# A change to a kernel

A Trainium2 kernel in raw Bass. Each change is traced through the code before it is run; then its result is given, and at the end why.

## The inputs

The reference program's inputs, by name, type and shape:

~~~text
x: float32 [32, 256, 256]
ctx_1024: float32 [32, 77, 256]
mask_1xSxS2_ff0: float32 [1, 256, 77]
g_xattn: float32 [2]
g_ffn: float32 [2]
L0_xattn_kernel_q: float32 [1, 1, 256, 256]
L0_xattn_kernel_k: float32 [1, 1, 256, 256]
L0_xattn_kernel_v: float32 [1, 1, 256, 256]
L0_xattn_bias_q: float32 [256]
L0_xattn_bias_k: float32 [256]
L0_xattn_bias_v: float32 [256]
L0_ffn_k0: bool [512, 1024]
L0_ffn_k1: bool [1024, 1024]
L0_ffn_k2: bool [1024, 256]
L0_ffn_s0: float32 []
L0_ffn_s1: float32 []
L0_ffn_s2: float32 []
L1_xattn_Wq: float32 [256, 256]
L1_xattn_Wkv: float32 [32, 256]
L1_xattn_Wc: float32 [256, 256]
L1_ffn_gate_w: float32 [256, 64]
L1_ffn_shared_gate_w: float32 [256, 1]
L1_ffn_shared_gate_up_w: float32 [256, 1024]
L1_ffn_shared_down_w: float32 [512, 256]
L1_ffn_expert_gate_up_w: float32 [64, 256, 256]
L1_ffn_expert_down_w: float32 [64, 128, 256]
~~~

## The kernel

This version passes the check below. Parts that the changes do not touch are left out, as marked.

~~~python
from contextlib import ExitStack
import numpy as np
import concourse.bass as bass
from concourse import mybir
F32 = mybir.dt.float32
F16 = mybir.dt.float16
BF16 = mybir.dt.bfloat16
I32 = mybir.dt.int32
U32 = mybir.dt.uint32
U8 = mybir.dt.uint8
ALU = mybir.AluOpType
ACT = mybir.ActivationFunctionType
AX = mybir.AxisListType.X
P = 128
NB, S, D = 32, 256, 256
S2 = 77
T2, C2 = S // P, D // P
F = 1024
FK = F // P
# ... lines 20 to 25 stand in the diff
NT = NB * S
XR = D + E
TW = XR + 1
# ... lines 29 to 35 stand in the diff
PARTS = [(k, h, h * S2 - k * P) for k in range(PC) for h in range(HC) if -S2 < h * S2 - k * P < P]
def parts_of(k):
    mine = [i for i, part in enumerate(PARTS) if part[0] == k]
    return slice(mine[0], mine[-1] + 1), PARTS[mine[0]][1], PARTS[mine[-1]][1]
# ... lines 40 to 45 left out
        self.sem, self.per = sem, per
    def nth(self, j, b):
        return b * self.per + j + 1
class Steps:
    def __init__(self, eng, sem, per):
        self.eng, self.sem, self.per = eng, sem, per
    def start(self, b):
        self.base, self.k = b * self.per, 0
# ... lines 54 to 57 left out
    def wait(self):
        self.eng.wait_ge(self.sem, self.base + self.k)
    def end(self):
        assert self.k == self.per, (self.k, self.per)
def build(nc, x, ctxT, maskT, g_xattn, g_ffn, wq0, wk0, wv0, bq0, bk0, bv0, k0, k1, k2, s0, s1, s2,
          wqT1, wkvT1, wcT1, gates_w, sgu_w, sdown_w, e_wts, out, table):
    es = ExitStack()
    with es:
        def sb(name, shape, dt=F32):
            return es.enter_context(nc.sbuf_tensor(name, shape, dt))
        def sem(name):
            return es.enter_context(nc.semaphore(name))
# ... lines 70 to 74 left out
        ps_lg = es.enter_context(nc.psum_tensor("ps_lg", [P, 2, 512], F32))
        ps_pt0 = es.enter_context(nc.psum_tensor("ps_pt0", [P, 512], F32))
        ps_m = es.enter_context(nc.psum_tensor("ps_m", [P, 512], F32))
        ps_tr = es.enter_context(nc.psum_tensor("ps_tr", [P, 512], F32))
        ps_yo = es.enter_context(nc.psum_tensor("ps_yo", [P, 512], F32))
        ps_pt = [ps_pt0, ps_yo]
        ps_turned = [ps_tr] * 5
        ps_eg = [ps_tr, ps_m]
        ps_row, ps_carried = ps_pt0, ps_yo
        def turned(k):
            return ps_pt[k % 2][:, 0:len(TURNED[k % 2]) * P].rearrange("p (c n) -> p c n", n=P)
        def two(ap):
            return ap[:, :].rearrange("p (a n) -> p a n", a=2)
# ... lines 88 to 99 stand in the diff
        spare = sb("spare", [P, 2])
        sc = sb("sc", [P, 16])
        G0X, F0, G1X, G1F = (sc[:, i:i + 1] for i in range(4))
        raw = sb("raw", [P, 7])
# ... lines 104 to 116 left out
        wb0, wb1, wb2 = (held[:, i:j].bitcast(F16).rearrange("p (c n) -> p c n", c=c)
                         for i, j, c in zip(places[4:7], places[5:8], (C2, FK, FK)))
        assert 8 * EW <= places[4] and 16 * EW <= places[7]
        wq_h, wq_l = sb("wq_h", [P, C2, D], F16), sb("wq_l", [P, C2, D], F16)
        wk_h, wk_l = sb("wk_h", [P, C2, D], F16), sb("wk_l", [P, C2, D], F16)
        VN = D + DH
        wv_h, wv_l = sb("wv_h", [P, C2, VN], F16), sb("wv_l", [P, C2, VN], F16)
        wkr_h, wkr_l = sb("wkr_h", [P, C2, P], F16), sb("wkr_l", [P, C2, P], F16)
        wp_h, wp_l = sb("wp_h", [P, C2, D], F16), sb("wp_l", [P, C2, D], F16)
        wc_h, wc_l = sb("wc_h", [P, C2, D], F16), sb("wc_l", [P, C2, D], F16)
# ... lines 127 to 131 left out
        mT = sb("mT", [S2, S])
        x0 = sb("x0", [P, T2, D])
        ctx = sb("ctx", [P, C2, S2])
        ctx_h, ctx_l = sb("ctx_h", [P, C2, P], F16), sb("ctx_l", [P, C2, P], F16)
        xn = [sb(f"xn{i}", [P, T2, D]) for i in range(3)]
        xt_h = [sb(f"xt{i}_h", [P, C2, S], F16) for i in range(4)]
        xt_l = [sb(f"xt{i}_l", [P, C2, S], F16) for i in range(4)]
# ... lines 139 to 143 left out
        q32 = sb("q32", [P, C2, S])
# ... lines 145 to 148 left out
        kr32 = sb("kr32", [P, S2])
        s32 = sb("s32", [S2, S])
        l32 = sb("l32", [S2, S])
        o32 = sb("o32", [P, T2, D])
        x1 = sb("x1", [P, T2, D])
        x1_kept = sb("x1_kept", [P, T2, D])
        h0_h, h0_l = sb("h0_h", [P, FK, S], F16), sb("h0_l", [P, FK, S], F16)
        h1_h, h1_l = sb("h1_h", [P, FK, S], F16), sb("h1_l", [P, FK, S], F16)
# ... lines 157 to 170 stand in the diff
        vb = sb("vb", [P, len(PARTS), 2, VW], F16)
        rmax = [sb(f"rmax{i}", [P, HC]) for i in range(2)]
        p32 = sb("p32", [P, PC * P])
        pt_h, pt_l = sb("pt_h", [P, PC, P], F16), sb("pt_l", [P, PC, P], F16)
        rden = sb("rden", [P, HC])
        att = sb("att", [P, T2, D])
        at_h, at_l = sb("at_h", [P, C2, S], F16), sb("at_l", [P, C2, S], F16)
# ... lines 178 to 180 left out
        th = sb("th", [P, IS // P, S])
        ga = sb("ga", [P, 4, S])
        ac = sb("ac", [P, SK, S])
        ac_h, ac_l = sb("ac_h", [P, SK, S], F16), sb("ac_l", [P, SK, S], F16)
# ... lines 185 to 191 left out
        chosen = sb("chosen", [P, T2, E], F16)
# ... lines 193 to 214 left out
        same = [sb(f"same{i}", [P, P]) for i in range(2)]
        moved = [sb(f"moved{i}", [P, 1]) for i in range(2)]
        consts2 = sem("consts2")
# ... lines 218 to 232 left out
        q_rdy, q_ev, s_rdy, s_ev, l_ok = sem("q_rdy"), sem("q_ev"), sem("s_rdy"), sem("s_ev"), sem("l_ok")
        sv_rdy, sv_ev, x1_ok = sem("sv_rdy"), sem("sv_ev"), sem("x1_ok")
        l0_rdy, l0_hi, l0_lo = (many(n, FK // 2) for n in ("l0_rdy", "l0_hi", "l0_lo"))
# ... lines 236 to 242 stand in the diff
        cnt_rdy, mrow_ok, vc_ok = sem("cnt_rdy"), sem("mrow_ok"), sem("vc_ok")
        lg_rdy, z_ok, p_ok = (many(n, 4) for n in ("lg_rdy", "z_ok", "p_ok"))
        pt_rdy, pt_hi_ok, pt_lo_ok = (many(n, 8) for n in ("pt_rdy", "pt_hi_ok", "pt_lo_ok"))
# ... lines 246 to 250 left out
        cp_rdy, pos_ev, slots_ok, scattered, xr_out = (sem(n) for n in ("cp_rdy", "pos_ev", "slots_ok", "scattered", "xr_out"))
# ... lines 252 to 269 left out
        def on(b):
            return not isinstance(b, int) or 0 <= b < NB
# ... lines 272 to 302 left out
        def _(sp):
            def load_split(k):
                src, dst = splits[k][:2]
                sp.dma_start(dst, src).then_inc(split_in[k], 16)
# ... lines 307 to 310 left out
            def load_x(b):
                w(sp, x1_ok, b)
                sp.dma_start(x0[:, :, :], x[bass.ds(b, 1)].rearrange("o (t p) d -> p (o t) d", p=P)).then_inc(x_in, 16)
            def load_ctx(b):
                w(sp, ctx_split, b)
                sp.dma_start(ctx[:, :, :], ctxT[bass.ds(b, 1)].rearrange("o (c p) k -> p (o c) k", p=P)).then_inc(ctx_in, 16)
            def pass_rows(b):
                sp.wait_ge(ch_ok, b + 1)
                sp.wait_ge(ln_nm[3], 2 * b + 2)
                if written(b)[0] is xs:
                    w(sp, scattered, 16 * T2 * TOPK * b)
                sp.dma_start(written(b)[0][:, :, 0:XR], xr[:, :, :]).then_inc(xr_out, 16)
            def store_x4(b):
                sp.wait_ge(x4_ok, b + 1)
                sp.dma_start(out[bass.ds(b * S, S)].rearrange("(t p) n -> p t n", p=P), x4[:, :, :]).then_inc(x4_out, 16)
# ... lines 326 to 331 left out
            for dst, src in small:
                sp.dma_start(dst, src.partition_broadcast(P)).then_inc(small_dma, 16)
            sp.dma_start(bqk[:, 0, :], bq0).then_inc(small_dma, 16)
            sp.dma_start(bqk[:, 1, :], bk0).then_inc(small_dma, 16)
            sp.dma_start(mT[:, :], maskT).then_inc(small_dma, 16)
            for k in range(3):
# ... lines 338 to 344 stand in the diff
                sp.dma_start(table[es.start * CAP:es.stop * CAP].rearrange("(e c) n -> c e n", c=CAP),
                             xg[1][:, :].unsqueeze(1).to_broadcast([P, len(es), TW])).then_inc(table_dma, 16)
            sp.wait_ge(bools_ok, 1)
            load_split(9)
            sp.wait_ge(bools_ok, 2)
# ... lines 350 to 362 left out
            with sp.Fori(3, NB - 2) as n:
# ... lines 364 to 367 left out
            def load_weights(e, u):
                w(sp, e_dn, e - XD + 1)
                sp.dma_start(ew[u][:, :, :], e_wts[bass.ds(e, 1)].rearrange("o p k n -> p (o k) n")).then_inc(e_w[u], 16)
            def load_held(i):
                sp.dma_start(held[:, i * EW:(i + 1) * EW].rearrange("p (k n) -> p k n", k=3), e_wts[i * XD + XD - 1]).then_inc(
                    held_w[i // 8], 16)
            sp.wait_ge(setup_lo, 10)
            sp.wait_ge(setup_hi, 10)
            sp.wait_ge(bools_ok, 3)
# ... lines 377 to 384 left out
            sp.wait_ge(l2_rdy, NB)
# ... lines 386 to 390 left out
            def load_rows(e, u):
                w(sp, e_wt, e - XD + 1)
                w(sp, e_aid, e - XD + 1)
                w(sp, e_same, e - XD + 1)
                sp.dma_start(xg[u][:, :], table[bass.ds(e * CAP, CAP)]).then_inc(e_x[u], 16)
# ... lines 396 to 400 left out
            sp.wait_ge(scattered, 16 * T2 * TOPK * NB)
            for e in range(XD):
                load_rows(e, e)
            each_expert(sp, load_expert, XD)
            for par in range(2):
                sp.wait_ge(e_out[par], outs(E - 2 + par, par))
        @block.gpsimd
        def _(pool):
# ... lines 409 to 435 stand in the diff
                   allow_small_or_imprecise_dtypes=True).then_inc(consts2, 1)
            g.iota(tokf[:, :], pattern=[[P, T2]], base=-S, channel_multiplier=1,
                   allow_small_or_imprecise_dtypes=True).then_inc(consts2, 1)
            g.iota(spare[:, :], pattern=[[CAP, 2]], base=NT + CAP, channel_multiplier=1,
                   allow_small_or_imprecise_dtypes=True).then_inc(consts2, 1)
            g.memset(ones16[:, :], 1.0).then_inc(consts2, 1)
            g.memset(pad_in[:, :], 0.0).then_inc(consts2, 1)
            g.memset(minushalf[:, :], -0.5).then_inc(consts2, 1)
            g.memset(carry[:, :], 0.0).then_inc(consts2, 1)
            g.memset(ctx_h[:, :, :], 0.0).then_inc(consts2, 1)
            g.memset(ctx_l[:, :, :], 0.0).then_inc(consts2, 1)
            for rows in xg:
                g.memset(rows[:, 0:XR], 0.0).then_inc(consts2, 1)
            g.memset(xg[1][:, XR:TW], float(NT)).then_inc(consts2, 1)
# ... lines 450 to 456 stand in the diff
                pool.wait_ge(ctx_in, 16 * b + 16)
                w(pool, v_rdy, b)
                w(pool, cx_ok, 2 * b)
# ... lines 460 to 462 left out
                g.tensor_tensor(ctx_l[:, :, 0:S2], ctx[:, :, :], ctx_h[:, :, 0:S2], ALU.subtract).then_inc(ctx_split, 1)
            def take_ctx(b):
# ... lines 465 to 467 left out
                g.tensor_copy(cx_h[:, :, :], ctx_h[:, :, 0:S2]).then_inc(cx_ok, 1)
                g.tensor_copy(cx_l[:, :, :], ctx_l[:, :, 0:S2]).then_inc(cx_ok, 1)
            def take_keys(b):
                pool.wait_ge(kp_ev, b + 1)
                pool.wait_ge(vp_ev, b + 1)
                w(pool, lg_rdy.sem, lg_rdy.nth(3, b - 1))
                w(pool, vc_ok, b)
                plain(1)
                g.tensor_copy(vpc[:, :], vp32[:, :]).then_inc(kr_hi, 1)
# ... lines 477 to 486 stand in the diff
                if group == "a":
                    pool.wait_ge(slots_ok, b + 1)
                    pool.wait_ge(tok_ok, b + 1)
# ... lines 490 to 498 left out
                rows, slots = written(b)
                for i in GROUPS[group]:
                    t, k = divmod(i, TOPK)
                    g.indirect_dma_start(
                        out=table, out_offset=bass.IndirectOffsetOnAxis(ap=slots[:, t, k:k + 1], axis=0),
                        in_=rows[:, t, :], in_offset=None, bounds_check=NT - 1, oob_is_err=False,
# ... lines 505 to 511 left out
            def ln_coef(i, b):
                pool.wait_ge(ln_st[i], b + 1)
                g.tensor_tensor(rs[i][:, :], nt[i][:, 0, :], minushalf[:, :], ALU.pow).then_inc(ln_root[i], 1)
                if i == 0:
                    pool.wait_ge(ln_root[i], b + 1)
                    g.tensor_tensor(nb[i][:, :], nt[i][:, 1, :], rs[i][:, :], ALU.mult).then_inc(ln_cf[i], 1)
            def ln_norm(b):
# ... lines 519 to 522 left out
                for t in range(T2):
                    last = g.tensor_scalar(xn[0][:, t, :], x0[:, t, :], rs[0][:, t:t + 1], nb[0][:, t:t + 1], ALU.mult, ALU.add)
                last.then_inc(ln_nm[0], 1)
# ... lines 526 to 577 left out
            def add_out(e, u):
# ... lines 579 to 582 left out
                g.indirect_dma_start(
                    out=out, out_offset=bass.IndirectOffsetOnAxis(ap=aid[u][:, 0:1], axis=0),
                    in_=ey[u][:, :], in_offset=None, bounds_check=NT + 3 * CAP - 1, oob_is_err=False,
                    compute_op=ALU.add).then_inc(e_out[u % 2], 16)
# ... lines 587 to 590 left out
        def _(act):
            a = nc.scalar
            def split_high(ks):
                for k in ks:
                    src, landed, hi, lo = splits[k]
                    act.wait_ge(split_in[k], 16)
                    if hi is None:
                        for h in range(HC):
                            last = a.activation(wkr_h[:, :, h * DH:(h + 1) * DH], landed, ACT.Copy, scale=WS)
                        last.then_inc(setup_hi, 1)
                    else:
                        a.activation(hi, landed, ACT.Copy, scale=WS).then_inc(setup_hi, 1)
# ... lines 603 to 609 stand in the diff
                    w(act, xr_out, 16 * b)
                for t in range(T2):
                    a.activation(dst[:, t, 0:D], src[:, t, :], ACT.Identity, bias=nb[i][:, t:t + 1],
# ... lines 613 to 616 left out
            def a_kv(b):
                act.wait_ge(kv_rdy, b + 1)
                w(act, s_rdy, b)
                w(act, handoff, b)
                for c in range(C2):
                    a.activation(kp32[:, c, :], ps_lg[:, 0, c * P:c * P + S2], ACT.Relu, bias=bqk[:, 1, c:c + 1], scale=1 / WS)
                a.activation(kr32[:, :], ps_lg[:, 0, 2 * P:2 * P + S2], ACT.Copy, scale=1 / (WS * float(np.sqrt(DH)))).then_inc(kp_ev, 1)
# ... lines 624 to 628 left out
            def a_q(b):
                act.wait_ge(q_rdy, b + 1)
                for c in range(C2):
                    ins = a.activation(q32[:, c, :], ps_lg[:, 1, c * S:(c + 1) * S], ACT.Relu, bias=bqk[:, 0, c:c + 1], scale=1 / WS)
                ins.then_inc(q_ev, 1)
            def a_s(b):
                act.wait_ge(s_rdy, b + 1)
                w(act, l_ok, b)
                a.activation(s32[:, :], ps_lg[0:S2, 0, 0:S], ACT.Relu, scale=1 / 16.0).then_inc(s_ev, 1)
            def a_sv(b):
                act.wait_ge(sv_rdy, b + 1)
                w(act, x1_ok, b)
                a.activation(o32[:, :, :], ps_lg[:, 1, :].rearrange("p (t n) -> p t n", t=T2), ACT.Relu).then_inc(sv_ev, 1)
            def b_l0(j, b):
                if j == 0:
                    w(act, l1_rdy.sem, l1_rdy.nth(3, b - 1))
                act.wait_ge(l0_rdy.sem, l0_rdy.nth(j, b))
                a.activation(h0_h[:, 2 * j:2 * j + 2, :], two(bank[j % 2]), ACT.Relu).then_inc(l0_hi.sem, 1)
            def b_l1(j, b):
                act.wait_ge(l1_rdy.sem, l1_rdy.nth(j, b))
                w(act, l2_rdy, b)
                a.activation(h1_h[:, 2 * j:2 * j + 2, :], two(bank[j % 2]), ACT.Relu).then_inc(l1_hi.sem, 1)
            def c_qp(b):
                act.wait_ge(qp_rdy, b + 1)
                a.activation(qp_h[:, :, :], two(ps_m), ACT.Copy, scale=1 / WS).then_inc(qp_hi, 1)
# ... lines 654 to 666 left out
            def c_vb(b):
                act.wait_ge(vb_rdy, b + 1)
                a.activation(vb[:, :, :, :].rearrange("p s a n -> p (s a n)"), ps_tr[:, 0:len(PARTS) * 2 * VW], ACT.Copy).then_inc(vb_ok, 1)
# ... lines 670 to 677 left out
            def d_gu(j, b):
                act.wait_ge(gu_rdy.sem, gu_rdy.nth(j, b))
                w(act, gu_ac.sem, gu_ac.nth(j, b - 1))
                a.activation(th[:, j, :], bank[j % 2][:, 0:S], ACT.Tanh, scale=0.5 / WS).then_inc(gu_th.sem, 1)
# ... lines 682 to 794 left out
            def weighted(e, u):
# ... lines 796 to 798 left out
                a.activation(ey0[u % 2][:, :], ps_lg[:, u % 2, 0:D], ACT.Copy, scale=ewt[u][:, 0:1]).then_inc(e_y0, 1)
# ... lines 800 to 820 left out
        def _(pe):
            mm = nc.tensor.matmul
# ... lines 823 to 866 left out
            def a_q(b):
                w(pe, p_ok.sem, p_ok.nth(3, b - 2))
                pe.wait_ge(tr_lo[0], b + 1)
                feature_major(ps_lg[:, 1, :].rearrange("p (a n) -> p a n", a=2), wq_h, wq_l, xt_h[0], xt_l[0]).then_inc(q_rdy, 1)
# ... lines 871 to 882 left out
            def b_l0(j, b):
                if j == 0:
                    pe.wait_ge(tr_lo[1], b + 1)
                    w(pe, gu_ac.sem, gu_ac.nth(2, b - 2))
                elif j == 1:
                    w(pe, gu_ac.sem, gu_ac.nth(3, b - 2))
                else:
                    pe.wait_ge(l0_lo.sem, l0_lo.nth(j - 2, b))
                for m in (2 * j, 2 * j + 1):
                    for k, (s_, m_) in enumerate([(wb0[:, c, m * P:(m + 1) * P], xp[:, c, :]) for xp in (xt_h[1], xt_l[1]) for c in range(C2)]):
                        ins = mm(two(bank[j % 2])[:, m % 2, :], s_, m_, start=(k == 0), stop=(k == 3))
                ins.then_inc(l0_rdy.sem, 1)
            def b_l1(m, b):
                j = m // 2
                if m % 2 == 0:
                    if j < 2:
                        pe.wait_ge(l0_lo.sem, l0_lo.nth(j + 2, b))
                        pe.wait_ge(l0_lo.sem, l0_lo.nth(3, b))
                    else:
                        pe.wait_ge(l1_lo.sem, l1_lo.nth(j - 2, b))
                for i, hp in enumerate((h0_h, h0_l)):
                    for k in range(FK):
                        ins = mm(two(bank[j % 2])[:, m % 2, :], wb1[:, k, m * P:(m + 1) * P], hp[:, k, :],
                                 start=(i == 0 and k == 0), stop=(i == 1 and k == FK - 1))
                if m % 2:
                    ins.then_inc(l1_rdy.sem, 1)
            def b_l2(t, b):
# ... lines 910 to 912 left out
                for k in range(FK):
                    if t == 0 and k == FK - 2:
                        pe.wait_ge(l1_lo.sem, l1_lo.nth(3, b))
                    for i, hp in enumerate((h1_h, h1_l)):
                        ins = mm(two(ps_yo)[:, t, :], hp[:, k, t * P:(t + 1) * P], wb2[:, k, :],
# ... lines 918 to 924 left out
            def c_am(b):
                pe.wait_ge(qp_lo, b + 1)
                pe.wait_ge(cx_ok, 2 * b + 2)
                for t in range(T2):
                    tt = slice(t * P, (t + 1) * P)
                    ins = three(ps_tr[:, t * S2:(t + 1) * S2],
                                [(qp_h[:, c, tt], qp_l[:, c, tt], cx_h[:, c, :], cx_l[:, c, :]) for c in range(C2)])
                ins.then_inc(am_rdy, 1)
            def c_cnt(b):
                pe.wait_ge(hot_ok, b + 1)
                for t in range(T2):
                    mm(ps_tr[:, 2 * P:2 * P + S2], ones16[:, :], hot[:, t, :], start=(t == 0), stop=(t == T2 - 1))
                for t in range(T2):
                    ins = mm(ps_tr[0:S2, 3 * P:3 * P + 1], hot[:, t, :], ones16[:, 0:1], start=(t == 0), stop=(t == T2 - 1))
                ins.then_inc(cnt_rdy, 1)
            def c_lg(r, b):
                t, c = divmod(r, C2)
                if r == 0:
# ... lines 943 to 956 stand in the diff
                    pe.wait_ge(p_ok.sem, p_ok.nth(k // 2, b))
                if k >= 2:
                    pe.wait_ge(pt_lo_ok.sem, pt_lo_ok.nth(k - 2, b))
# ... lines 960 to 963 left out
                for j, block in enumerate(TURNED[k % 2]):
                    ins = nc.tensor.transpose(turned(k)[:, j, :], p32[:, block * P:(block + 1) * P], ident[:, :])
                ins.then_inc(pt_rdy.sem, 1)
            def c_vb(b):
                pe.wait_ge(vc_ok, b + 1)
                for i, (k, h, at) in enumerate(PARTS):
                    ins = mm(ps_tr[:, i * 2 * VW:(i + 1) * 2 * VW], wide[:, P - at:2 * P - at], vc2[:, :, :].rearrange("p a n -> p (a n)"),
                             start=True, stop=True)
                ins.then_inc(vb_rdy, 1)
            def c_av(r, b):
# ... lines 974 to 979 left out
                for k in range(PC):
                    mine, h0, h1 = parts_of(k)
                    for half, pt in enumerate((pt_h, pt_h, pt_l)):
# ... lines 983 to 992 left out
            def token_major(dst, xh, xl, wh, wl, kk):
                for t in range(T2):
                    tt = slice(t * P, (t + 1) * P)
# ... lines 996 to 1035 left out
            def d_dn(t, b):
                w(pe, x2_ok, b + 2 if not isinstance(b, int) else min(b + 2, NB))
                tt = slice(t * P, (t + 1) * P)
                for k in range(SK):
                    if t == 0:
                        pe.wait_ge(ac_lo.sem, ac_lo.nth(k, b))
                    ins = three(two(ps_yo)[:, t, :], [(ac_h[:, k, tt], ac_l[:, k, tt], dn_h[:, k, :], dn_l[:, k, :])],
# ... lines 1043 to 1045 left out
            def first(n):
                m, c, d = n + 1, n - 1, n - 2
                if on(n):
                    b_l0(0, n)
                if on(c):
                    c_qp(c)
                if on(n):
                    b_l0(1, n)
                    b_l0(2, n)
# ... lines 1055 to 1057 left out
                    d_dn(0, d)
                if on(n):
                    b_l0(3, n)
                if on(c):
# ... lines 1062 to 1072 stand in the diff
                    c_lg(1, c)
                    c_pt(1, c)
                if on(n):
                    b_l1(2, n)
# ... lines 1077 to 1083 left out
                if on(n):
                    b_l1(3, n)
# ... lines 1086 to 1092 left out
                if on(n):
                    b_l1(4, n)
                if on(c):
                    c_av(2, c)
                if on(n):
                    b_l1(5, n)
# ... lines 1099 to 1142 left out
            def last_batch(b):
# ... lines 1144 to 1149 left out
                d_gu(1, b)
                d_cp(b)
                d_gu(2, b)
# ... lines 1153 to 1159 stand in the diff
            body(0)
            pe.wait_ge(setup_lo, 10)
            body(1)
# ... lines 1163 to 1178 left out
            def ids_across(e, u):
                if within(e, -1) and isinstance(e, int):
                    w(pe, e_same, e - 1)
                mm(ps_row[:, 0:CAP], xg[u][:, XR:TW].to_broadcast([P, P]), ident[:, :], start=True, stop=True).then_inc(e_row, 1)
# ... lines 1183 to 1194 left out
            def down(e, u):
                pe.wait_ge(e_ac, e + 1)
                w(pe, e_y0, e - 1)
                mm(ps_lg[:, u % 2, 0:D], eac[u % 2][:, :], ew[u][:, 2, :], start=True, stop=True).then_inc(e_dn, 1)
            def carried(e, u):
                pe.wait_ge(e_same, e + 1 if within(e, 1) else e)
                pe.wait_ge(e_y, e)
                mm(ps_carried[:, 0:D], same[u % 2][:, :], ey[(u - 1) % XD][:, :], start=True, stop=True).then_inc(e_cr, 1)
# ... lines 1203 to 1217 left out
        def _(dve):
# ... lines 1219 to 1224 left out
            def split_low(ks):
                for k in ks:
                    src, landed, hi, lo = splits[k]
                    dve.wait_ge(setup_hi, k + 1)
                    if hi is None:
                        for h in range(HC):
                            hs = slice(h * DH, (h + 1) * DH)
                            last = v.scalar_tensor_tensor(wkr_l[:, :, hs], landed, WS, wkr_h[:, :, hs], ALU.mult, ALU.subtract)
                        last.then_inc(setup_lo, 1)
                    else:
                        v.scalar_tensor_tensor(lo, landed, WS, hi, ALU.mult, ALU.subtract).then_inc(setup_lo, 1)
# ... lines 1236 to 1271 left out
            def ln_sums(i, b, src, made, each=1):
# ... lines 1273 to 1275 left out
                for t in range(T2):
                    last = v.bn_stats(stats[i][:, t, :], src[:, t, :])
                ln_chain[i].did(last)
            def ln_moments(i):
# ... lines 1280 to 1282 left out
                for t in range(T2):
                    last = v.bn_aggr(mv[i][:, t, :], stats[i][:, t, :])
# ... lines 1285 to 1287 left out
                v.tensor_scalar(nt[i][:, 0, :], mv[i][:, :, 1], EPS, None, ALU.add).then_inc(ln_st[i], 1)
                ch.end()
            def ln_shift(i, b):
                dve.wait_ge(ln_root[i], b + 1)
                v.tensor_tensor(nb[i][:, :], nt[i][:, 1, :], rs[i][:, :], ALU.mult).then_inc(ln_cf[i], 1)
# ... lines 1293 to 1295 left out
            def tr_low(i, b, lo, hi):
                dve.wait_ge(tr_hi[i], b + 1)
                v.tensor_tensor(lo[:, :, :], two(ps_turned[i]), hi[:, :, :], ALU.subtract).then_inc(tr_lo[i], 1)
            def a_v(b):
                dve.wait_ge(v_rdy, b + 1)
                w(dve, vr_ev, b)
                v.scalar_tensor_tensor(v32[:, :], ps_pt0[0:S2, 0:D], 1 / WS, bv[0:S2, :], ALU.mult, ALU.add).then_inc(v_ev, 1)
            def a_l(b):
                dve.wait_ge(s_ev, b + 1)
                w(dve, sv_rdy, b)
                v.tensor_tensor(l32[:, :], s32[:, :], mT[:, :], ALU.add).then_inc(l_ok, 1)
            def a_x1(b):
# ... lines 1308 to 1310 left out
                v.scalar_tensor_tensor(x1[:, :, :], o32[:, :, :], G0X, x0[:, :, :], ALU.mult, ALU.add).then_inc(x1_ok, 1)
            def b_lo(hi, lo, hh, hl, j, b):
                dve.wait_ge(hi.sem, hi.nth(j, b))
                v.scalar_tensor_tensor(hl[:, 2 * j:2 * j + 2, :], two(bank[j % 2]), 0.0, hh[:, 2 * j:2 * j + 2, :],
                                       ALU.max, ALU.subtract).then_inc(lo.sem, 1)
            def b_l0(j, b):
                b_lo(l0_hi, l0_lo, h0_h, h0_l, j, b)
            def b_l1(j, b):
                b_lo(l1_hi, l1_lo, h1_h, h1_l, j, b)
            def b_x2(b):
                dve.wait_ge(l2_rdy, b + 1)
                dve.wait_ge(x1_copied, b + 1)
                w(dve, x3_ok, b)
                w(dve, ln_nm[2], 2 * b)
                v.scalar_tensor_tensor(x2[:, :, :], two(ps_yo), F0, x1_kept[:, :, :], ALU.mult, ALU.add).then_inc(x2_ok, 1)
# ... lines 1326 to 1331 stand in the diff
                plain(1)
                for t in range(T2):
                    last = v.max(am8[:, t, :], ps_tr[:, t * S2:(t + 1) * S2])
                cch.did(last)
                cch.wait()
                plain(2)
                for t in range(T2):
                    last = v.max_index(ami[:, t, :], am8[:, t, :], ps_tr[:, t * S2:(t + 1) * S2])
                cch.did(last)
                cch.wait()
                cch.did(v.tensor_copy(amf[:, :], ami[:, :, 0]))
                cch.wait()
                for t in range(T2):
                    last = v.tensor_scalar(hot[:, t, :], iota_k[:, :], amf[:, t:t + 1], None, ALU.is_equal)
# ... lines 1346 to 1353 stand in the diff
                v.tensor_copy(vc2[:, 0, DH:VW], cnt[:, :])
                dve.wait_ge(handoff, b + 1)
                cch.did(v.tensor_scalar(vc[:, :], vpc[:, :], cnt[:, 0:1], None, ALU.mult))
# ... lines 1357 to 1359 left out
                v.tensor_tensor(vc2[:, 1, 0:DH], vc[:, :], vc2[:, 0, 0:DH], ALU.subtract).then_inc(vc_ok, 1)
                cch.end()
            def c_max(r, b):
                dve.wait_ge(lg_rdy.sem, lg_rdy.nth(r, b))
                lg = ps_lg[:, :, 0:HB * S2].rearrange("p g (h k) -> p g h k", k=S2)
# ... lines 1365 to 1369 left out
            def c_pt(k, b):
                dve.wait_ge(pt_hi_ok.sem, pt_hi_ok.nth(k, b))
                cc = slice(TURNED[k % 2].start, TURNED[k % 2].stop)
                v.tensor_tensor(pt_l[:, cc, :], turned(k), pt_h[:, cc, :], ALU.subtract).then_inc(pt_lo_ok.sem, 1)
            def c_norm(r, b):
                t, c = divmod(r, C2)
                dve.wait_ge(av_rdy.sem, av_rdy.nth(r, b))
                av = ps_m[:, 0:HC * VW].rearrange("p (h n) -> p h n", n=VW)
                v.reciprocal(rden[:, :], av[:, :, DH]).then_inc(av_dve, 1)
                dve.wait_ge(av_dve, 5 * b + r + 2)
                v.tensor_tensor(att[:, t, c * P:(c + 1) * P].rearrange("p (h n) -> p h n", n=DH), av[:, :, 0:DH],
                                rden[:, :].unsqueeze(2).to_broadcast([P, HC, DH]), ALU.mult).then_inc(av_ev.sem, 1)
            def c_x3(b):
                dve.wait_ge(wc_rdy, b + 1)
                w(dve, x4_ok, b)
                v.scalar_tensor_tensor(x3[:, :, :], two(ps_m), G1X, x2[:, :, :], ALU.mult, ALU.add).then_inc(x3_ok, 1)
            def d_max(b):
                dve.wait_ge(rt_rdy, b + 1)
                plain(3)
                for t in range(T2):
                    last = v.max(lt8[:, t, :], ps_pt0[:, t * (E + 1):t * (E + 1) + E])
                last.then_inc(lt_ok, 1)
                dve.wait_ge(lt_ok, b + 1)
                v.tensor_scalar(ltm[:, :], lt8[:, :, 0], -1 / WS, None, ALU.mult).then_inc(rt_max, 1)
            def d_choose(b):
# ... lines 1395 to 1397 left out
                for t in range(T2):
                    last = v.max(e8[:, t, :], ex[:, t, :])
# ... lines 1400 to 1402 left out
                for t in range(T2):
                    last = v.match_replace(erp[:, t, :], e8[:, t, :], ex[:, t, :], -1.0)
# ... lines 1405 to 1411 left out
                for t in range(T2):
                    last = v.scalar_tensor_tensor(xr[:, t, D:XR], ex[:, t, :], er8[:, t:t + 1], chosen[:, t, :], ALU.mult, ALU.mult)
                last.then_inc(ch_ok, 1)
            def d_pos(b):
# ... lines 1416 to 1419 left out
                v.tensor_tensor(carry[:, :], ps_tr[:, T2 * E:(T2 + 1) * E], carry[:, :], ALU.add).then_inc(pos_ev, 1)
            def d_slots(b):
                rows, slots = written(b)
# ... lines 1423 to 1430 left out
                for t in range(T2):
                    last = v.max(v8[:, t, :], val[:, t, :])
# ... lines 1433 to 1435 left out
                v.tensor_copy(rows[:, :, XR], tokf[:, :]).then_inc(tok_ok, 1)
                v.tensor_scalar(slots[:, :, :], v8[:, :, :], -1.0, float(NT), ALU.mult, ALU.add).then_inc(slots_ok, 1)
                rch.end()
            def d_gu(j, b):
                dve.wait_ge(gu_th.sem, gu_th.nth(j, b))
                two_ = two(bank[j % 2])
                v.scalar_tensor_tensor(ga[:, j, :], th[:, j, :], 1.0, two_[:, 0, :], ALU.add, ALU.mult).then_inc(gu_dve, 1)
                dve.wait_ge(gu_dve, 4 * b + j + 1)
                v.scalar_tensor_tensor(ac[:, j, :], ga[:, j, :], 0.5 / (WS * WS), two_[:, 1, :], ALU.mult, ALU.mult).then_inc(gu_ac.sem, 1)
            def d_ac(j, b):
                dve.wait_ge(ac_hi.sem, ac_hi.nth(j, b))
                v.tensor_tensor(ac_l[:, j, :], ac[:, j, :], ac_h[:, j, :], ALU.subtract).then_inc(ac_lo.sem, 1)
            def d_x4(b):
# ... lines 1449 to 1451 left out
                v.tensor_scalar(sgc[:, :], sgt[:, :], 1.0, G1F, ALU.add, ALU.mult).then_inc(sg_ok, 1)
                dve.wait_ge(sg_ok, b + 1)
                for t in range(T2):
                    last = v.scalar_tensor_tensor(x4[:, t, :], two(ps_yo)[:, t, :], sgc[:, t:t + 1], x3[:, t, :], ALU.mult, ALU.add)
                last.then_inc(x4_ok, 1)
            def first(n):
# ... lines 1458 to 1464 left out
                if on(n):
                    b_l0(0, n)
# ... lines 1467 to 1471 left out
                if on(n):
                    b_l0(1, n)
                if on(c):
# ... lines 1475 to 1484 stand in the diff
                    c_max(0, c)
                if on(m) and on(n):
                    ln_first(m)
# ... lines 1488 to 1500 left out
                if on(n):
                    b_l1(0, n)
# ... lines 1503 to 1562 left out
            def last_batch(b):
# ... lines 1564 to 1576 left out
                d_ac(0, b)
                d_ac(1, b)
                d_gu(2, b)
                d_gu(3, b)
# ... lines 1581 to 1592 stand in the diff
            body(0)
            split_low(FOR_D)
            body(1)
            body(2)
# ... lines 1597 to 1601 left out
            def match(e, u):
                dve.wait_ge(e_row, e)
                w(dve, e_cr, e - 2)
                v.tensor_scalar(same[u % 2][:, :], ps_row[:, 0:CAP], xg[(u - 1) % XD][:, XR:TW], None, ALU.is_equal).then_inc(e_same, 1)
            def weight(e, u):
                dve.wait_ge(e_tr, e + 1)
                v.tensor_scalar(ewt[u][:, :], xg[u][:, bass.ds(D + e, 1)], sc[:, 7:8], None, ALU.mult).then_inc(e_wt, 1)
            def targets(e, u):
# ... lines 1610 to 1614 left out
                v.tensor_scalar(aid[u][:, :], moved[u % 2][:, :], spare[:, u % 2:u % 2 + 1], xg[u][:, XR:TW], ALU.mult, ALU.max).then_inc(e_aid, 1)
            def summed(e, u):
# ... lines 1617 to 1619 left out
                if within(e, -1):
                    dve.wait_ge(e_cr, e)
                    v.tensor_tensor(ey[u][:, :], ey0[u % 2][:, :], ps_carried[:, 0:D], ALU.add).then_inc(e_y, 1)
                else:
                    v.tensor_copy(ey[u][:, :], ey0[u % 2][:, :]).then_inc(e_y, 1)
            def expert(e, u):
# ... lines 1626 to 1632 left out
                v.scalar_tensor_tensor(ega[u % 2][:, :], eth[u % 2][:, :], 1.0, bank[u % 2][:, 0:P], ALU.add, ALU.mult).then_inc(e_ga, 1)
                dve.wait_ge(e_ga, e + 1)
                v.scalar_tensor_tensor(eac[u % 2][:, :], ega[u % 2][:, :], 0.5, bank[u % 2][:, P:2 * P], ALU.mult, ALU.mult).then_inc(e_ac, 1)
# ... lines 1636 to 1672 left out
~~~

## The check

Each version is built for the chip and then run in the instruction-level simulator with its race detector on. The run must end, and the outputs must be finite and agree with the reference within bounds. A version can fail by a data race, a semaphore race, a deadlock, NaN or inf, wrong values, a read of memory that it has not written, or a refusal by the build. The simulator fills memory that was never written with NaN and refuses most reads of bytes that still belong to an earlier tile.

## Change 1, to the kernel above

~~~diff
--- before.py
+++ after.py
@@ -20,6 +20,9 @@
 H, DH = 16, 16
 HC = P // DH
 HB = HC // 2
+PH = 2
+HP = HC // PH
+Q4 = P // 4
 VW = DH + 1
 E, IE, IS, CAP, TOPK = 64, 128, 512, 128, 8
 SK = IS // P
@@ -29,7 +32,7 @@
 EPS = 1e-5
 WS = 64.0
 HS = 1.0 / 32
-NEG = -1e30
+FAR = 61440.0
 XD = 4
 PC = -(-HC * S2 // P)
 TURNED = [range(0, 3), range(3, PC)]
@@ -88,12 +91,12 @@
         ident = sb("ident", [P, P])
         ones16 = sb("ones16", [P, P], F16)
         before16 = sb("before16", [P, P], F16)
-        row0 = sb("row0", [P, P], BF16)
         iota_k = sb("iota_k", [P, S2])
         wide = sb("wide", [S2, 3 * P], F16)
         ebase = sb("ebase", [P, E])
         headmask = sb("headmask", [P, HC])
         halfmask = sb("halfmask", [P, HB])
+        pairmask = sb("pairmask", [P, PH])
         pad_in = sb("pad_in", [P, 1])
         minushalf = sb("minushalf", [P, T2])
         tokf = sb("tokf", [P, T2])
@@ -157,14 +160,14 @@
         x2 = sb("x2", [P, T2, D])
         cx_h, cx_l = sb("cx_h", [P, C2, S2], F16), sb("cx_l", [P, C2, S2], F16)
         kr_h, kr_l = sb("kr_h", [P, S2], F16), sb("kr_l", [P, S2], F16)
-        kb_h, kb_l = sb("kb_h", [P, HB, S2], F16), sb("kb_l", [P, HB, S2], F16)
+        kst = sb("kst", [P, PH, S2], F16)
+        qst = sb("qst", [P, C2, HP, S], F16)
         vpc = sb("vpc", [S2, DH])
         qp_h, qp_l = sb("qp_h", [P, C2, S], F16), sb("qp_l", [P, C2, S], F16)
         am8 = sb("am8", [P, T2, 8])
         ami = sb("ami", [P, T2, 8], U32)
         amf = sb("amf", [P, T2])
         hot = sb("hot", [P, T2, S2], F16)
-        mrow = sb("mrow", [P, HB, S2], BF16)
         cnt = sb("cnt", [S2, 1])
         vc = sb("vc", [S2, DH])
         vc2 = sb("vc2", [S2, 2, VW], F16)
@@ -236,7 +239,7 @@
         l1_rdy, l1_hi, l1_lo = (many(n, FK // 2) for n in ("l1_rdy", "l1_hi", "l1_lo"))
         l2_rdy, x2_ok = sem("l2_rdy"), sem("x2_ok")
         lt_ok, sg_ok = sem("lt_ok"), sem("sg_ok")
-        cx_ok, kr_hi = sem("cx_ok"), sem("kr_hi")
+        cx_ok, kr_hi, qst_ok = sem("cx_ok"), sem("kr_hi"), sem("qst_ok")
         handoff, kb_ok, ctx_hi = sem("handoff"), sem("kb_ok"), sem("ctx_hi")
         qp_rdy, qp_hi, qp_lo = sem("qp_rdy"), sem("qp_hi"), sem("qp_lo")
         am_rdy, hot_ok, c_dve = sem("am_rdy"), sem("hot_ok"), sem("c_dve")
@@ -338,7 +341,7 @@
                 load_bools(k)
             for k in FOR_C:
                 load_split(k)
-            sp.wait_ge(consts2, 31)
+            sp.wait_ge(consts2, 29)
             for k in range(3):
                 sp.dma_start(out[NT + k * CAP:NT + (k + 1) * CAP], xg[0][:, 0:D]).then_inc(table_dma, 16)
             def clear_table(es):
@@ -409,27 +412,24 @@
             g = nc.gpsimd
             g.memset(ident[:, :], 0.0).then_inc(consts2, 1)
             g.memset(before16[:, :], 1.0).then_inc(consts2, 1)
-            g.memset(row0[:, :], 0.0).then_inc(consts2, 1)
             g.memset(headmask[:, :], 1.0).then_inc(consts2, 1)
             g.memset(wide[:, :], 0.0).then_inc(consts2, 1)
-            pool.wait_ge(consts2, 5)
+            pool.wait_ge(consts2, 4)
             g.affine_select(out=ident[:, :], in_=ident[:, :], compare_op=ALU.not_equal, fill=1.0,
                             base=0, pattern=[[-1, P]], channel_multiplier=1).then_inc(consts2, 1)
             g.affine_select(out=before16[:, :], in_=before16[:, :], compare_op=ALU.is_gt, fill=0.0,
                             base=0, pattern=[[1, P]], channel_multiplier=-1).then_inc(consts2, 1)
-            g.affine_select(out=row0[:, :], in_=row0[:, :], compare_op=ALU.not_equal, fill=1.0,
-                            base=0, pattern=[[0, P]], channel_multiplier=1).then_inc(consts2, 1)
             g.affine_select(out=headmask[:, :], in_=headmask[:, :], compare_op=ALU.is_ge, fill=0.0,
                             base=0, pattern=[[-DH, HC]], channel_multiplier=1).then_inc(consts2, 1)
             g.affine_select(out=wide[:, :], in_=wide[:, :], compare_op=ALU.not_equal, fill=1.0,
                             base=P, pattern=[[-1, 3 * P]], channel_multiplier=1).then_inc(consts2, 1)
-            pool.wait_ge(consts2, 10)
+            pool.wait_ge(consts2, 8)
             g.affine_select(out=headmask[:, :], in_=headmask[:, :], compare_op=ALU.is_gt, fill=0.0,
                             base=DH, pattern=[[DH, HC]], channel_multiplier=-1).then_inc(consts2, 1)
-            g.affine_select(out=row0[:, :], in_=row0[:, :], compare_op=ALU.not_equal, fill=1.0,
-                            base=-P // 2, pattern=[[0, P]], channel_multiplier=1).then_inc(consts2, 1)
-            pool.wait_ge(consts2, 12)
+            pool.wait_ge(consts2, 9)
             g.tensor_tensor(halfmask[:, :], headmask[:, 0:HB], headmask[:, HB:HC], ALU.add).then_inc(consts2, 1)
+            pool.wait_ge(consts2, 10)
+            g.tensor_tensor(pairmask[:, :], halfmask[:, 0:PH], halfmask[:, PH:HB], ALU.add).then_inc(consts2, 1)
             g.iota(iota_k[:, :], pattern=[[1, S2]], base=0, channel_multiplier=0,
                    allow_small_or_imprecise_dtypes=True).then_inc(consts2, 1)
             g.iota(ebase[:, :], pattern=[[-CAP, E]], base=NT, channel_multiplier=0,
@@ -450,7 +450,7 @@
             g.memset(vc2[:, :, :], 0.0).then_inc(consts2, 1)
             g.memset(p32[:, HC * S2:PC * P], 0.0).then_inc(consts2, 1)
             g.memset(pool_pad[:, :], 0.0).then_inc(consts2, 1)
-            pool.wait_ge(consts2, 31)
+            pool.wait_ge(consts2, 29)
             def plain(site):
                 return g.tensor_tensor(pool_pad[:, site:site + 1], pad_in[:, :], pad_in[:, :], ALU.mult)
             def split_ctx(b):
@@ -477,10 +477,12 @@
                 g.tensor_copy(kr_h[:, :], kr32[:, :]).then_inc(kr_hi, 1)
                 pool.wait_ge(kr_hi, 2 * b + 2)
                 g.tensor_tensor(kr_l[:, :], kr32[:, :], kr_h[:, :], ALU.subtract).then_inc(handoff, 1)
-                hm = halfmask[:, :].unsqueeze(2).to_broadcast([P, HB, S2])
                 pool.wait_ge(handoff, b + 1)
-                g.tensor_tensor(kb_h[:, :, :], kr_h[:, :].unsqueeze(1).to_broadcast([P, HB, S2]), hm, ALU.mult).then_inc(kb_ok, 1)
-                g.tensor_tensor(kb_l[:, :, :], kr_l[:, :].unsqueeze(1).to_broadcast([P, HB, S2]), hm, ALU.mult).then_inc(kb_ok, 1)
+                for rows, part in ((slice(0, 2 * Q4), kr_h), (slice(2 * Q4, 3 * Q4), kr_l)):
+                    n = rows.stop - rows.start
+                    g.tensor_tensor(kst[rows, :, :], part[rows, :].unsqueeze(1).to_broadcast([n, PH, S2]),
+                                    pairmask[rows, :].unsqueeze(2).to_broadcast([n, PH, S2]), ALU.mult).then_inc(kb_ok, 1)
+                    pool.wait_ge(kb_ok, 2 * b + (1 if part is kr_h else 2))
             GROUPS = {"a": range(0, 2), "b": range(2, 3), "c": range(3, 4), "d": range(4, 6), "e": range(6, 7), "f": range(7, 8),
                       "g": range(8, 9), "h": range(9, 10), "i": range(10, 12), "j": range(12, 14), "k": range(14, T2 * TOPK)}
             def scatter(b, group):
@@ -603,7 +605,7 @@
             split_high(FOR_A)
             act.wait_ge(small_dma, 16 * 9)
             a.activation(tg[:, :], raw[:, 0:4], ACT.Tanh).then_inc(gates_tanh, 1)
-            act.wait_ge(consts2, 31)
+            act.wait_ge(consts2, 29)
             def ln_norm(i, b, src, dst):
                 act.wait_ge(ln_cf[i], b + 1)
                 if i == 3:
@@ -943,14 +945,13 @@
                     pe.wait_ge(sv_ev, b + 2 if not isinstance(b, int) else min(b + 2, NB))
                     pe.wait_ge(kb_ok, 2 * b + 2)
                     pe.wait_ge(mrow_ok, b + 1)
+                    pe.wait_ge(qst_ok, b + 1)
                 else:
                     pe.wait_ge(p_ok.sem, p_ok.nth(r - 1, b))
                 tt = slice(t * P, (t + 1) * P)
-                for i, (keys, queries) in enumerate([(mrow, None), (kb_h, qp_h), (kb_l, qp_h), (kb_h, qp_l)]):
-                    for g_ in range(2):
-                        rows = slice(g_ * 64, (g_ + 1) * 64)
-                        ins = mm(ps_lg[:, g_, 0:HB * S2], row0[rows, :] if queries is None else queries[rows, c, tt], keys[rows, :, :],
-                                 start=(i == 0), stop=(i == 3))
+                for p in range(HP):
+                    g_, at = divmod(p, HP // 2)
+                    ins = mm(ps_lg[:, g_, at * PH * S2:(at + 1) * PH * S2], qst[:, c, p, tt], kst[:, :, :], start=True, stop=True)
                 ins.then_inc(lg_rdy.sem, 1)
             def c_pt(k, b):
                 if k % 2 == 0:
@@ -1062,11 +1063,12 @@
                     c_cnt(c)
                 if on(d):
                     d_dn(1, d)
+                if on(n):
+                    b_l1(0, n)
                 if on(c):
                     c_lg(0, c)
                     c_vb(c)
                 if on(n):
-                    b_l1(0, n)
                     b_l1(1, n)
                 if on(c):
                     c_pt(0, c)
@@ -1153,7 +1155,7 @@
                 d_gu(3, b)
                 d_dn(0, b)
                 d_dn(1, b)
-            pe.wait_ge(consts2, 31)
+            pe.wait_ge(consts2, 29)
             pe.wait_ge(setup_lo, 5)
             body(-1)
             pe.wait_ge(bools_ok, 3)
@@ -1326,6 +1328,14 @@
             def c_qp(b):
                 dve.wait_ge(qp_hi, b + 1)
                 v.scalar_tensor_tensor(qp_l[:, :, :], two(ps_m), 1 / WS, qp_h[:, :, :], ALU.mult, ALU.subtract).then_inc(qp_lo, 1)
+            def c_stack(b):
+                dve.wait_ge(qp_lo, b + 1)
+                for p in range(HP):
+                    mine = slice(p * Q4, (p + 1) * Q4)
+                    v.tensor_copy(qst[Q4:2 * Q4, :, p, :], qp_l[mine, :, :])
+                    v.tensor_copy(qst[0:Q4, :, p, :], qp_h[mine, :, :])
+                    last = v.tensor_copy(qst[2 * Q4:3 * Q4, :, p, :], qp_h[mine, :, :])
+                last.then_inc(qst_ok, 1)
             def c_argmax(b):
                 dve.wait_ge(am_rdy, b + 1)
                 cch.start(b)
@@ -1346,8 +1356,9 @@
                 last.then_inc(hot_ok, 1)
             def c_counts(b):
                 dve.wait_ge(cnt_rdy, b + 1)
-                v.tensor_scalar(mrow[:, :, :], ps_tr[:, 2 * P:2 * P + S2].unsqueeze(1).to_broadcast([P, HB, S2]),
-                                0.0, NEG, ALU.is_equal, ALU.mult).then_inc(mrow_ok, 1)
+                far = slice(3 * Q4, P)
+                v.tensor_scalar(kst[far, :, :], ps_tr[far, 2 * P:2 * P + S2].unsqueeze(1).to_broadcast([Q4, PH, S2]),
+                                0.0, -FAR, ALU.is_equal, ALU.mult).then_inc(mrow_ok, 1)
                 cch.did(v.tensor_copy(cnt[:, :], ps_tr[0:S2, 3 * P:3 * P + 1]))
                 cch.wait()
                 w(dve, vb_rdy, b)
@@ -1475,10 +1486,11 @@
                     c_argmax(c)
                 if on(n):
                     b_l0(2, n)
+                if on(n):
+                    b_l0(3, n)
                 if on(c):
                     c_counts(c)
-                if on(n):
-                    b_l0(3, n)
+                    c_stack(c)
                 if on(d):
                     d_x4(d)
                 if on(c):
@@ -1581,12 +1593,13 @@
                 d_ac(2, b)
                 d_ac(3, b)
                 d_x4(b)
+            v.memset(qst[3 * Q4:P, :, :, :], FAR)
             ln_first(0)
             split_low(FOR_A)
             fold_gates()
             from_bools(0)
             from_bools(1)
-            dve.wait_ge(consts2, 31)
+            dve.wait_ge(consts2, 29)
             body(-1)
             from_bools(2)
             split_low(FOR_C)
~~~

### Trace

1. The diff, hunk by hunk.
- Constants: PH = 2, HP = 4, Q4 = 32; NEG is replaced by FAR = 61440.
- Buffers: row0, kb_h, kb_l and mrow go; pairmask [128, 2], kst [128, 2, 77] fp16 and qst [128, 2, 4, 256] fp16 arrive.
- Semaphores: qst_ok is new; the printed consts2 totals go from 31 to 29, and the inner waits become 4, 8, 9, 10.
- Pool: the row0 work goes, pairmask is made, and take_keys writes kst rows 0-63 and 64-95.
- PE: c_lg waits on qst_ok and issues four single matmuls into ps_lg; b_l1(0) moves ahead of c_lg(0).
- DVE: c_stack is new, c_counts writes kst rows 96-127, b_l0(3) moves ahead of c_counts, and a memset of qst rows 96-127 comes at the start.

2. The consts2 count. Four memsets (ident, before16, headmask, wide) give 4, met by `pool.wait_ge(consts2, 4)`. Four affine_selects give 8. The second headmask select gives 9, halfmask 10, pairmask 11. The old code stood at 13 after halfmask (5 + 5 + 2 + 1) and needed 18 more to reach 31. The 18 later ones are untouched, so 11 + 18 = 29. Each inner wait equals all increments issued so far, so no subset can satisfy it. The printed waits on SP, Pool, ACT, PE and DVE all say 29. The count agrees.

3. pairmask. headmask[p, h] is 1 for h = p // 16, and halfmask[p, j] is 1 for j = (p // 16) mod 4. `halfmask[:, 0:PH] + halfmask[:, PH:HB]` adds columns 0 and 2, then 1 and 3, so pairmask[p, i] is 1 for i = (p // 16) mod 2. Its first reader, take_keys, runs behind Pool's wait for 29.

4. Is the new product the same sum? `wkr_h[:, :, h * DH:(h + 1) * DH]` copies one source to every head, so kr rows repeat with period 16. kst rows 0-31 and 32-63 hold kr_h, rows 64-95 kr_l, each masked to a head of the pair. qst for pair p holds qp_h rows 32p..32p+31 in rows 0-31, qp_l in 32-63, qp_h in 64-95. The contraction gives qh·kh + ql·kh + qh·kl, the three old terms. For p = 3 the rows are 96-127, heads 6 and 7; divmod(3, 2) gives bank 1 and columns 154-307. The old group 1 put heads 4-7 at columns 0-307, and heads 6, 7 land in the same place. p = 0 gives bank 0, columns 0-153.

5. The mask. kst rows 96-127 hold (count == 0) · -61440, and qst there holds 61440. Both fit fp16 (61440 = 1.875 · 2^15). A masked key gets 32 · -3.77e9, about -1.2e11, finite in fp32; an unmasked one gets a signed zero times 61440, which is 0. Could -1.2e11 be too weak against -1e30? Against logits of ordinary size an exponential of it is 0 either way. The softmax lines are left out.

6. PSUM flags. Four matmuls with start=True share two banks. The Trainium skill's PSUM page says that first_mm clears only written-bits over the bank, not data. Each group is one matmul on its own columns and nothing accumulates later, so clearing the neighbour's bits is harmless. Column 307 ends at byte 1232 of 2048, and 154 columns is under 512.

7. Operand rules. c_stack copies 32 partitions between starts at multiples of 32, with one input each, so the two-input quadrant hang cannot arise from it. Pool's operands start together at 0 or 64 and are all SBUF. `ps_tr[far, ...]` is a DVE read of PSUM with an SBUF fp16 output. Stationary 128×128 and moving 128×154 are both fp16.

8. Written before read. c_lg reads all 128 rows of kst and qst. kst 0-95 is covered by `pe.wait_ge(kb_ok, 2 * b + 2)`: two increments a batch, with Pool's own waits at 2b+1 and 2b+2. For b = 0 these are 1 and 2; for b = 31, 63 and 64. kst 96-127 is covered by mrow_ok, and qst 0-95 by `pe.wait_ge(qst_ok, b + 1)`. The memset of qst 96-127 has no increment; does qst_ok cover it? It is issued on DVE long before c_stack, with many DVE waits on completed later work between, and the skill calls DVE a strict FIFO whose next op waits for the pipe to empty. The eleven copies before `last.then_inc(qst_ok, 1)` rest on that too, as `v.tensor_copy(vc2[:, 0, DH:VW], cnt[:, :])` before vc_ok does. The DRAIN warning there concerns same-engine reads of fresh data; c_stack's read of qp_l is guarded by `dve.wait_ge(qp_lo, b + 1)`, and qp_lo follows qp_hi, so qp_h has landed too.

9. Overwrites. kst 0-95 for b: take_keys has `w(pool, lg_rdy.sem, lg_rdy.nth(3, b - 1))`. kst 96-127: c_counts waits cnt_rdy, raised by a PE matmul after c_lg(3, b-1), and matmuls complete in program order. qst: the same cnt_rdy wait precedes c_stack on DVE. qp_h now has a second DVE reader, c_stack; ACT's c_qp(b+1) waits only qp_rdy. PE raises that after c_lg(0, b), which waited for qst_ok = b+1, so the copies are done. qp_l is rewritten by DVE itself, behind qp_hi from that same chain. kr_h and kr_l are rewritten after Pool's kb_ok waits.

10. Semaphore order. Can qst_ok reach b+2 before PE passes its wait for b+1? c_stack(b+1) follows cnt_rdy(b+1), issued by PE after that wait. The kb_ok increments of the next batch follow lg_rdy(3, b). Both closed.

11. The reorder. DVE runs b_l0(2), b_l0(3), c_counts, c_stack; PE runs b_l0(3), c_cnt, d_dn(1), b_l1(0), c_lg(0). b_l1(0) needs l0_lo(2) and l0_lo(3). DVE gives both before waiting on cnt_rdy. DVE's b_l0(3) waits on ACT after PE's b_l0(3), which precedes c_cnt on PE and needs l0_lo(1). c_lg(0) needs qst_ok, behind c_counts, which needs cnt_rdy and handoff; neither needs c_lg(0) of that batch. With the old DVE order, b_l1(0) ahead of c_lg would still have had cnt_rdy first, so no cycle appears there either. ACT's call order is left out; ACT's c_vb(c) ahead of its b_l0(3, n), for one, would close a cycle, which no printed line shows.

12. Banks in the reorder. b_l1(0) writes bank[0] after l0_lo(2), DVE's last read of that bank. ps_tr is next rewritten by c_vb after vc_ok, which follows both count reads in c_counts.

13. Space. Added per partition: 8 + 308 + 4096 bytes; removed: 256 + 1232 + 616. Growth is about 2.3 KB, and the total cannot be formed from the printed lines.

14. Weighing. No fault stands on the printed lines. The riskiest new access is c_stack's DVE read of qp_h against ACT's next write, closed by `pe.wait_ge(qst_ok, b + 1)` in c_lg ahead of the next qp_rdy. What remains open is the unprinted ACT order and the SBUF total. The forecast is that it passes.

Verdict before the run: it passes the check (chance of passing: 83 in 100).

### Result

The version failed with a data race.

~~~text
RaceCondition: Serialization hazard (Pool instruction with Q7 core 4 reading SBUF partitions 64-79 then Pool instruction with Q7 core 0 reading SBUF partitions 64-79): the earlier instruction completes at semaphore $220 >= 256 and engine Pool has only waited for $220 >= 0 when the current instruction issues; two Q7 cores both reading, or both writing, the same 16 SBUF partitions at the same time can corrupt data and hang the Pool engine (seen on trn2 hardware). Make the Pool engine wait for the earlier instruction's completion before it issues the current one.
Earlier instruction:
I-607 :  PL DMACopy out=[dt.float32@table_set:[[321, 8192], [1, 321]]] in=[dt.float32@xs_set+321:[[642, 128], [1, 321]], dt.int32@slot_set+15:[[16, 128], [1, 1]], R[Pool_val_8191_605]] queue=qPoolDynamic mode=Copy oob_is_err=False cce_op=AluOpType.bypass single_packet=False ant_dge_precooked=False  update:S[scattered]+=16
Current instruction:
I-628 :  PL TensorTensor wait:S[kb_ok]>=R[Pool_tmp_625] out=[dt.float16@kst_set+9856:[[154, 32], [1, 154]]] in=[dt.float16@kr_l_set+4928:[[77, 32], [0, 2], [1, 77]], dt.float32@pairmask_set+128:[[2, 32], [1, 2], [0, 77]]] op=AluOpType.mult  update:S[kb_ok]++1
~~~

## Trying a fix

The message pairs batch 0's last scatter (`slot_set+15`; 16 scatters of 16 make the 256) with the second product of `take_keys`, on `kr_l_set+4928`, which is 64 rows of 77. Pool has waited for 0 on `scattered`. The scatter's core 4 reads partitions 64-79. A Pool compute instruction counts its cores from its operand's start, so `slice(2 * Q4, 3 * Q4)` gives 64-79 to core 0. The wait for `kb_ok` orders the first product, not the scatter. A repair can keep each partition on one core or wait for the scatters. Starting at 0 keeps the overlap: write rows 0-95 from `kr_l`, wait, then overwrite rows 0-63 from `kr_h`. The `kr_h` slice already starts at 0; no other printed Pool compute operand starts elsewhere.

~~~diff
--- before.py
+++ after.py
@@ -479,9 +479,9 @@
                 g.tensor_tensor(kr_l[:, :], kr32[:, :], kr_h[:, :], ALU.subtract).then_inc(handoff, 1)
                 pool.wait_ge(handoff, b + 1)
-                for rows, part in ((slice(0, 2 * Q4), kr_h), (slice(2 * Q4, 3 * Q4), kr_l)):
+                for rows, part in ((slice(0, 3 * Q4), kr_l), (slice(0, 2 * Q4), kr_h)):
                     n = rows.stop - rows.start
                     g.tensor_tensor(kst[rows, :, :], part[rows, :].unsqueeze(1).to_broadcast([n, PH, S2]),
                                     pairmask[rows, :].unsqueeze(2).to_broadcast([n, PH, S2]), ALU.mult).then_inc(kb_ok, 1)
-                    pool.wait_ge(kb_ok, 2 * b + (1 if part is kr_h else 2))
+                    pool.wait_ge(kb_ok, 2 * b + (1 if part is kr_l else 2))
             GROUPS = {"a": range(0, 2), "b": range(2, 3), "c": range(3, 4), "d": range(4, 6), "e": range(6, 7), "f": range(7, 8),
                       "g": range(8, 9), "h": range(9, 10), "i": range(10, 12), "j": range(12, 14), "k": range(14, T2 * TOPK)}
~~~

Both products now start at partition 0, so core 4 serves 64-79 in the product as in the scatter. The overwrite of rows 0-63 follows the wait for 2b+1, and PE still waits for 2b+2, so the final rows are `kr_h`, `kr_h`, `kr_l`. Counts and space are unchanged, and rows 96-127 stay with DVE. The remaining risk is a later fault hidden by this stop: the unsignalled `qst` memset, the mask's magnitude, or an unprinted order. Two early batches ran first, which favours a pass. Chance of passing: 86 in 100.

The patched version passed the check.

The run confirms that both products starting at partition 0 end the reported overlap; the patched version was not run on a chip. The patch cures the fault without a new wait and keeps the stacked keys. It gives up only that rows 0-63 are written twice. The forecast's "Two early batches ran first" is a guess at Pool's left-out call order: the 256 dates the scatter, not the batch of the product.

## Why change 1 failed

The deciding rule is in the message: two Q7 cores must not both read, or both write, the same 16 partitions at once. Different tensors do not help, since the partitions coincide.

Before the change, the products into `kb_h` and `kb_l` covered all 128 partitions from 0. Each core then met only its own 16 partitions in product and scatter alike, and Pool needed no wait for `scattered` there.

The hazard is real on trn2; whether these two instructions overlap in time on a chip was not run.

The trace in hindsight. Step 7 missed the fault. Its sentence "Pool's operands start together at 0 or 64 and are all SBUF" is true, but the step treated matching starts as sufficient and never asked which Q7 core serves partition 64 when the operand starts there. Steps 9 and 10 ordered `take_keys` against readers and writers of `kst`, but no step visited `scatter`, which is on the same Pool queue.

The printed code shows both halves: `part[rows, :]` with rows 64-95, and `ap=slots[:, t, k:k + 1]` over 128 partitions. The waits inside the new loop name only `kb_ok`. Pool's call order and some of its lines are left out, so that no wait for `scattered` stood between the two is known from the message. Step 14's list of what remains open missed this pair too.

Step 8's ground is also loose. The Trainium skill's Vector page says an instruction that is not held may start earlier. The last `qst` copy writes quadrant 2 after one that wrote quadrant 0, so by that page's model it is held until all earlier ones finish. The conclusion stands.

To carry over. When a change gives a Pool compute instruction an operand that starts above partition 0, or puts another Pool instruction beside one that has such an operand, work out which Q7 core touches each 16 partitions, and compare with every Pool instruction still incomplete, indirect DMAs and their offset reads included, even if no bytes are shared. The fault needs two different cores that both read, or both write, the same 16 partitions.
